# A change to a kernel

A Trainium2 kernel in Tile for eight cores. Each change is traced through the code before it is run; then its result is given, and at the end why.

## The inputs

From the reference program:

~~~python
kernel_name = 'mk_adaln_ffn_d1_seqx_r4_cf9f3c'
_drawn_inputs = setup_float32
def setup_float32(seed: int=0):
    np.random.seed(seed)
    _w = jnp.asarray
    def _rec_inputs():
        import jax
        import jax.numpy as jnp
        _rk = jax.random.key(0)
        x = -0.000125 + 0.9999 * jax.random.normal(jax.random.fold_in(_rk, 1), (128, 64, 256), jnp.float32)
        _lenS = 64 - jax.random.randint(jax.random.fold_in(_rk, 7), (128,), 0, max(1, 64 // 4) + 1, jnp.int32)
        _lenS2 = 64 - jax.random.randint(jax.random.fold_in(_rk, 8), (128,), 0, max(1, 64 // 4) + 1, jnp.int32)
        cond_1024 = 0.00513981 + 1.0024 * jax.random.normal(jax.random.fold_in(_rk, 11), (128, 256), jnp.float32)
        return (x, cond_1024)
    x, cond_1024 = _rec_inputs()
    def _L0_cond_setup():
        import jax, jax.numpy as jnp
        import numpy as np
        IN_FEATURES = 256
        OUT_FEATURES = 256
        BATCH = 32
        SEQ = 256
        EPS = 1e-08
        key = jax.random.key(0)
        k1, k2, k3 = jax.random.split(key, 3)
        Efou = jax.random.normal(k1, (BATCH, SEQ, IN_FEATURES), dtype=jnp.float32)
        y = jax.random.normal(k2, (BATCH, IN_FEATURES), dtype=jnp.float32)
        weight = jax.random.normal(k3, (IN_FEATURES, OUT_FEATURES), dtype=jnp.float32)
        return {'Efou': Efou, 'y': y, 'weight': weight}
    _L0_cond_all = _L0_cond_setup()
    _L0_cond_in = {k: v for k, v in _L0_cond_all.items() if k in ('weight',)}
    del _L0_cond_all
    def _L0_ffn_setup():
        import jax, jax.numpy as jnp
        import numpy as np
        TOP_K = 2
        CAP_FACTOR = 1.25
        def _gelu(x):
            return 0.5 * x * (1.0 + jnp.tanh(jnp.sqrt(2.0 / jnp.pi) * (x + 0.044715 * x ** 3)))
        key = jax.random.key(0)
        ks = jax.random.split(key, 6)
        B, S, D, F, E = (4, 512, 256, 1024, 8)
        return {'hidden_states': jax.random.normal(ks[0], (B, S, D), dtype=jnp.float32), 'wr': jax.random.normal(ks[1], (E, D), dtype=jnp.float32) * 0.02, 'w1': jax.random.normal(ks[2], (E, D, F), dtype=jnp.float32) * 0.02, 'b1': jnp.zeros((E, F), dtype=jnp.float32), 'w2': jax.random.normal(ks[3], (E, F, D), dtype=jnp.float32) * 0.02, 'b2': jnp.zeros((E, D), dtype=jnp.float32)}
    _L0_ffn_all = _L0_ffn_setup()
    _L0_ffn_in = {k: v for k, v in _L0_ffn_all.items() if k in ('wr', 'w1', 'b1', 'w2', 'b2')}
    del _L0_ffn_all
    return {'x': x, 'cond_1024': cond_1024, 'L0_cond_weight': _L0_cond_in['weight'], 'L0_ffn_wr': _L0_ffn_in['wr'], 'L0_ffn_w1': _L0_ffn_in['w1'], 'L0_ffn_b1': _L0_ffn_in['b1'], 'L0_ffn_w2': _L0_ffn_in['w2'], 'L0_ffn_b2': _L0_ffn_in['b2']}
def setup_float32(seed=0):
    import zlib
    import numpy as np
    out = dict(_drawn_inputs(seed))
    spreads = {'L0_ffn_b1': (0.0, 0.305), 'L0_ffn_b2': (0.0, 0.1)}
    factors = {}
    for name, (base, spread) in spreads.items():
        noise = np.random.default_rng([zlib.crc32(name.encode()), seed]).standard_normal(out[name].shape)
        drawn = base * np.exp(spread * noise) if base else spread * noise
        out[name] = jnp.asarray(drawn.astype(out[name].dtype))
    for name, factor in factors.items():
        out[name] = (out[name] * factor).astype(out[name].dtype)
    return out
def setup_inputs():
    return {k: jnp.asarray(v).astype(jnp.bfloat16) for k, v in setup_float32(0).items()}
~~~

## The kernel

This version passes the check below. Lines that stand in the diff are not repeated here, as marked.

~~~python
import numpy as np
import ml_dtypes
from contextlib import ExitStack
from concourse import bass, mybir
from concourse.libnrt import PhysicalAddress, get_dma_mask_from_physical, logical_to_physical_core_id
BF = mybir.dt.bfloat16
F16 = mybir.dt.float16
F32 = mybir.dt.float32
I32 = mybir.dt.int32
U16 = mybir.dt.uint16
ALU = mybir.AluOpType
# ... lines 12 to 23 stand in the diff
        "cond_1024": (("core_a", "core_b", "hbm"), None),
# ... lines 25 to 46 stand in the diff
def kernel(tc, ins, outs):
    nc = tc.nc
    out = outs[0]
    x, cond, W = ins["x"], ins["cond_1024"], ins["L0_cond_weight"]
    wr, w1, b1, w2, b2 = (ins["L0_ffn_" + n] for n in ("wr", "w1", "b1", "w2", "b2"))
    cb_np, ch_np, cf_np, low_np = _consts()
    cb_d = nc.inline_tensor(cb_np, name="cst_b")
    ch_d = nc.inline_tensor(ch_np, name="cst_h")
# ... lines 55 to 60 stand in the diff
        hp = st.enter_context(tc.sbuf_pool(name="hp", bufs=2))
# ... lines 62 to 68 stand in the diff
        lowt = cp.tile([128, 8], F32, name="lowt")
        W_sb = cp.tile([128, 2, 256], BF, name="W_sb")
        cond_sb = cp.tile([16, 256], BF, name="cond_sb")
# ... lines 72 to 151 stand in the diff
        M = cp.tile([128, 2, 16, 8], F32, name="M")
# ... lines 153 to 356 stand in the diff
                    pa0 = PhysicalAddress.from_phys(logical_to_physical_core_id(zero, arm.node_id_4),
                                                    node_id=arm.node_id_4)
                    if rank:
                        cc.remote_dma(recv_t[:, rank, hs], fin[:, hs], remote_sem=cc.sems[h], pid=pa0.pnc,
                                      routing_id=pa0.rid,
                                      dma_engine_mask=get_dma_mask_from_physical(arm.pa.phys, pa0.phys))
                    else:
                        if h == 0:
                            cc.wait_entry_barrier(synchronizes=[])
                        n = sum(get_dma_mask_from_physical(
                            logical_to_physical_core_id(zero + r, arm.node_id_4), pa0.phys).bit_count()
                            for r in range(1, 8))
                        cc.wait_inc(cc.sems[h], n, acquire=[recv_t[:, r, hs] for r in range(1, 8)])
# ... lines 370 to 372 stand in the diff
~~~

## The check

Each version is built for the chip and then run in the instruction-level simulator with its race detector on. The run must end, and the outputs must be finite and agree with the reference within bounds. A version can fail by a data race, a semaphore race, a deadlock, NaN or inf, wrong values, a read of memory that it has not written, or a refusal by the build. The simulator fills memory that was never written with NaN and refuses most reads of bytes that still belong to an earlier tile. Tile gives a tile its slot at its first write; tiles of one tag take their slots in the order in which the code first writes them, while other ready work may be reordered; a deadlock over slots is found when the kernel is built. The race detector takes semaphore waits and drains, with what follows from them, as order. Queue order serves between TensorE's matmuls and transposes, except in the row-tile case below; on another engine it does not order a compute instruction's write after an earlier compute instruction's read, whatever the distance. It also counts as data races, when nothing orders them, two engines on one PSUM bank and 32-partition quadrant, reads included; two matmuls from different row tiles of one tiling mode into one bank and quadrant; and two Pool instructions in which different Q7 cores both read or both write the same 16 partitions, the cores being counted from each operand's start partition. A wait on an engine's compute instruction covers its earlier compute instructions. Most reads of SBUF or PSUM bytes last written under another tensor's name are refused, padding included.

## Change 1, to the kernel above

~~~diff
--- before.py
+++ after.py
@@ -12,12 +12,15 @@
 ACTF = mybir.ActivationFunctionType
 AX = mybir.AxisListType
 ET = mybir.EngineType
-NTB = 8
 NE = 8
-CAP = 320
+NG = 2
+GT = 4
+GTOK = GT * 128
+CAP = 192
 CC = CAP // 16
 GCAP = 2560
-EST = 2048
+EST = 512
+CALLS = [(0, 1), (1, 5), (5, 8)]
 def input_shard_spec():
     return {
         "x": (("core_a", "core_b", "hbm"), None, None),
@@ -25,22 +28,20 @@
     }
 def _consts():
     p = np.arange(128)
-    ident = np.eye(128, dtype=np.float32)
-    cb = ident.astype(ml_dtypes.bfloat16)
+    cb = np.eye(128, dtype=np.float32).astype(ml_dtypes.bfloat16)
     tri = (p[:, None] < p[None, :]).astype(np.float16)
     ones = np.ones((128, 128), np.float16)
     io16 = np.tile(np.arange(16), (128, 1)).astype(np.float16)
     ior = (np.arange(NE)[:, None] * (EST // 16) + np.arange(CC)[None, :]).reshape(1, -1)
     ior = np.tile(ior, (128, 1)).astype(np.float16)
-    wgt = np.tile(8 - np.arange(8), (128, 1)).astype(np.float16)
     rep = (p[:, None] == p[None, :] % 16).astype(np.float16)
-    ch = np.concatenate([tri, ones, io16, ior, wgt, rep], 1)
+    io8 = np.tile(np.arange(8), (128, 1)).astype(np.float16)
+    eb = np.tile(np.tile(np.arange(8) * EST, GT), (128, 1)).astype(np.float16)
+    val = (np.arange(GT)[None, :] * 128 + p[:, None]).astype(np.float16)
+    ch = np.concatenate([tri, ones, io16, ior, rep, io8, eb, val], 1)
     same = (p[:, None] % 16 == p[None, :] % 16).astype(np.float32)
-    val = (2 * (np.arange(8)[None, :] * 128 + p[:, None])).astype(np.float32)
-    dm = (2 * (p[:, None] // 16 == np.arange(8)[None, :])).astype(np.float32)
-    eb = np.tile(np.arange(8) * EST, (128, 1)).astype(np.float32)
-    ey = np.tile(np.arange(8) * CAP, (128, 1)).astype(np.float32)
-    cf = np.concatenate([same, val, dm, eb, ey], 1)
+    dm = (p[:, None] // 16 == np.arange(8)[None, :]).astype(np.float32)
+    cf = np.concatenate([same, dm], 1)
     low = (np.arange(8)[None, :] < np.arange(8)[:, None]).astype(np.float32)
     low = np.tile(low[:, None, :], (1, 128, 1))
     return cb, ch, cf, low
@@ -55,6 +56,7 @@
     cf_d = nc.inline_tensor(cf_np, name="cst_f")
     low_d = nc.inline_tensor(low_np, name="cst_low")
     pid = nc.sync.partition_id()
+    groups = [list(range(8))]
     with ExitStack() as st:
         cp = st.enter_context(tc.sbuf_pool(name="cp", bufs=1))
         wp = st.enter_context(tc.sbuf_pool(name="wp", bufs=1))
@@ -62,7 +64,7 @@
         gp = st.enter_context(tc.sbuf_pool(name="gp", bufs=1))
         ps = st.enter_context(tc.psum_pool(name="ps", bufs=3))
         xf = x[:, :, :].flatten_outer_dims()
-        x_sb = cp.tile([128, NTB, 256], BF, name="x_sb")
+        x_sb = cp.tile([128, 8, 256], BF, name="x_sb")
         cbt = cp.tile([128, 128], BF, name="cbt")
         cht = cp.tile(list(ch_np.shape), F16, name="cht")
         cft = cp.tile(list(cf_np.shape), F32, name="cft")
@@ -72,80 +74,87 @@
         wr_sb = cp.tile([8, 256], BF, name="wr_sb")
         b1_sb = cp.tile([64, 128], BF, name="b1_sb")
         b2_sb = cp.tile([16, 128], BF, name="b2_sb")
+        b2r = cp.tile([1, NE, 256], BF, name="b2r")
         w1_sb = [wp.tile([128, 2, 1024], BF, name=f"w1_{e}") for e in range(NE)]
         w2_sb = [wp.tile([128, 8, 256], BF, name=f"w2_{e}") for e in range(NE)]
+        dum = cp.tile([128, 2], F32, name="dum")
+        eps = cp.tile([128, 1], F32, name="eps")
+        nc.vector.memset(eps[:], 1e-8)
+        nc.scalar.activation(dum[:, 0:1], eps[:], ACTF.Sqrt)
+        xv = xf.rearrange("(t p) d -> p t d", p=128)
         nc.sync.dma_start(out=cond_sb[:], in_=cond[:, :])
-        nc.scalar.dma_start(out=W_sb[:], in_=W[:, :].rearrange("(c p) o -> p c o", p=128))
-        nc.sync.dma_start(out=cbt[:], in_=cb_d[:, :])
+        nc.scalar.dma_start(out=cbt[:], in_=cb_d[:, :])
+        nc.sync.dma_start(out=W_sb[:], in_=W[:, :].rearrange("(c p) o -> p c o", p=128))
         nc.scalar.dma_start(out=wr_sb[:], in_=wr[:, :])
-        xv = xf.rearrange("(t p) d -> p t d", p=128)
         nc.sync.dma_start(out=x_sb[:, 0:4], in_=xv[:, 0:4])
-        nc.scalar.dma_start(out=x_sb[:, 4:8], in_=xv[:, 4:8])
-        nc.sync.dma_start(out=cht[:], in_=ch_d[:, :])
-        nc.scalar.dma_start(out=cft[:], in_=cf_d[:, :])
+        nc.scalar.dma_start(out=cht[:], in_=ch_d[:, :])
+        nc.sync.dma_start(out=x_sb[:, 4:8], in_=xv[:, 4:8])
         nc.sync.dma_start(out=b1_sb[:], in_=b1[:, :].rearrange("e (f p) -> (e f) p", p=128))
+        nc.sync.dma_start(out=w1_sb[0][:], in_=w1[0, :, :].rearrange("(c p) f -> p c f", p=128))
+        nc.sync.dma_start(out=w2_sb[0][:], in_=w2[0, :, :].rearrange("(c p) d -> p c d", p=128))
+        nc.sync.dma_start(out=cft[:], in_=cf_d[:, :])
         nc.sync.dma_start(out=b2_sb[:], in_=b2[:, :].rearrange("e (c p) -> (e c) p", p=128))
         nc.sync.dma_start(out=lowt[:], in_=low_d[bass.ds(pid, 1), :, :].rearrange("o p r -> (o p) r"))
-        for e in range(NE):
+        for e in range(1, NE):
             nc.sync.dma_start(out=w1_sb[e][:], in_=w1[e, :, :].rearrange("(c p) f -> p c f", p=128))
             nc.sync.dma_start(out=w2_sb[e][:], in_=w2[e, :, :].rearrange("(c p) d -> p c d", p=128))
+        nc.sync.dma_start(out=b2r[:], in_=b2[:, :].flatten().unsqueeze(0).rearrange("o (e d) -> o e d", e=NE))
         ident = cbt[:, :]
-        tri = cht[:, 0:128]
-        ones = cht[:, 128:256]
-        io16 = cht[:, 256:272]
-        ior = cht[:, 272:272 + NE * CC]
-        wgt = cht[:, 272 + NE * CC:280 + NE * CC]
-        rep = cht[0:16, 280 + NE * CC:408 + NE * CC]
-        same = cft[:, 0:128]
-        val = cft[:, 128:136]
-        dm = cft[:, 136:144]
-        eb = cft[:, 144:152]
-        ey = cft[:, 152:160]
+        o = 0
+        cc_ap = {}
+        for nm, w in (("tri", 128), ("ones", 128), ("io16", 16), ("ior", NE * CC), ("rep", 128), ("io8", 8),
+                      ("eb", 8 * GT), ("val", GT)):
+            cc_ap[nm] = cht[:, o:o + w]
+            o += w
+        tri, ones, io16, ior, io8 = (cc_ap[k] for k in ("tri", "ones", "io16", "ior", "io8"))
+        rep = cc_ap["rep"][0:16, :]
+        same, dm = cft[:, 0:128], cft[:, 128:136]
         def pt(shape, dt, nm):
             return ps.tile(shape, dt, name=nm, tag="a")
-        WT = cp.tile([128, 2, 256], BF, name="WT")
-        W2f = cp.tile([128, 2, 256], F32, name="W2f")
         cps = pt([128, 2, 16], BF, "cps")
         for c in range(2):
             nc.tensor.transpose(cps[:, c, :], cond_sb[:, c * 128:(c + 1) * 128], cbt[0:16, 0:16])
         ys = cp.tile([128, 2, 16], F32, name="ys")
+        ysb = cp.tile([128, 2, 16], BF, name="ysb")
+        ys2 = cp.tile([128, 2, 16], F32, name="ys2")
         nc.vector.tensor_scalar_mul(ys[:], cps[:], 1.0 / 16.0)
-        ys2 = cp.tile([128, 2, 16], F32, name="ys2")
         nc.vector.tensor_mul(ys2[:], ys[:], ys[:])
+        nc.gpsimd.tensor_copy(ysb[:], ys[:])
+        W2f = cp.tile([128, 2, 256], F32, name="W2f")
         nc.scalar.square(W2f[:], W_sb[:])
-        wps = pt([128, 2, 256], BF, "wps")
-        for oc in range(2):
-            for ic in range(2):
-                nc.tensor.transpose(wps[:, oc, ic * 128:(ic + 1) * 128], W_sb[:, ic, oc * 128:(oc + 1) * 128], ident)
-        nc.vector.tensor_copy(WT[:], wps[:])
-        rps = pt([128, 2, 8], BF, "rps")
-        for c in range(2):
-            nc.tensor.transpose(rps[:, c, :], wr_sb[:, c * 128:(c + 1) * 128], cbt[0:8, 0:8])
-        wrT = cp.tile([128, 2, 8], F32, name="wrT")
-        nc.vector.tensor_copy(wrT[:], rps[:])
         dps = pt([128, 2, 16], F32, "dps")
         for oc in range(2):
             for ic in range(2):
                 nc.tensor.matmul(dps[:, oc, :], lhsT=W2f[:, ic, oc * 128:(oc + 1) * 128], rhs=ys2[:, ic, :],
                                  start=ic == 0, stop=ic == 1)
         dsq = cp.tile([128, 2, 16], F32, name="dsq")
-        eps = cp.tile([128, 1], F32, name="eps")
-        nc.vector.memset(eps[:], 1e-8)
         nc.scalar.activation(dsq[:], dps[:], ACTF.Sqrt, bias=eps[:])
+        nc.scalar.activation(dum[:, 1:2], dsq[:, 0, 0:1], ACTF.Gelu_apprx_tanh)
         d = cp.tile([128, 2, 16], F32, name="d")
         nc.vector.reciprocal(d[:], dsq[:])
+        rps = pt([128, 2, 8], BF, "rps")
+        for c in range(2):
+            nc.tensor.transpose(rps[:, c, :], wr_sb[:, c * 128:(c + 1) * 128], cbt[0:8, 0:8])
+        wrT = cp.tile([128, 2, 8], F32, name="wrT")
+        nc.vector.tensor_copy(wrT[:], rps[:])
+        wps = pt([128, 2, 256], BF, "wps")
+        for oc in range(2):
+            for ic in range(2):
+                nc.tensor.transpose(wps[:, oc, ic * 128:(ic + 1) * 128], W_sb[:, ic, oc * 128:(oc + 1) * 128], ident)
+        WT = cp.tile([128, 2, 256], BF, name="WT")
+        nc.vector.tensor_copy(WT[:], wps[:])
         A = cp.tile([128, 2, 16, 8], F32, name="A")
         Ah = cp.tile([128, 2, 16, 8], BF, name="Ah")
         Al = cp.tile([128, 2, 16, 8], BF, name="Al")
         nc.vector.tensor_mul(A[:], d[:].unsqueeze(3).to_broadcast([128, 2, 16, 8]),
                              wrT[:].unsqueeze(2).to_broadcast([128, 2, 16, 8]))
-        nc.vector.tensor_copy(Ah[:], A[:])
+        nc.scalar.copy(Ah[:], A[:])
         nc.vector.tensor_sub(Al[:], A[:], Ah[:])
         mps = pt([128, 2, 16, 8], F32, "mps")
         for ic in range(2):
             k = 0
-            for oc in range(2):
-                for a in (Ah, Al):
+            for a in (Ah, Al):
+                for oc in range(2):
                     nc.tensor.matmul(mps[:, ic], lhsT=WT[:, oc, ic * 128:(ic + 1) * 128], rhs=a[:, oc],
                                      start=k == 0, stop=k == 3)
                     k += 1
@@ -153,204 +162,306 @@
         Mh = cp.tile([128, 2, 16, 8], BF, name="Mh")
         Ml = cp.tile([128, 2, 16, 8], BF, name="Ml")
         nc.vector.tensor_mul(M[:], mps[:], ys[:].unsqueeze(3).to_broadcast([128, 2, 16, 8]))
-        nc.vector.tensor_copy(Mh[:], M[:])
+        nc.scalar.copy(Mh[:], M[:])
         nc.vector.tensor_sub(Ml[:], M[:], Mh[:])
-        xT = cp.tile([128, 2, 1024], BF, name="xT")
-        xs = cp.tile([128, 2, 1024], BF, name="xs")
-        for c in range(2):
-            xps = pt([128, 1024], BF, "xps")
-            for tb in range(NTB):
-                nc.tensor.transpose(xps[:, tb * 128:(tb + 1) * 128], x_sb[:, tb, c * 128:(c + 1) * 128], ident)
-            nc.scalar.copy(xT[:, c, :], xps[:])
-            nc.vector.tensor_mul(xs[:, c, :].rearrange("p (b s) -> p b s", b=16),
-                                 xps[:].rearrange("p (b s) -> p b s", b=16),
-                                 ys[:, c, :].unsqueeze(2).to_broadcast([128, 16, 64]))
-        lps = pt([128, NTB, 16], F32, "lps")
-        for tb in range(NTB):
-            k = 0
+        class Grp:
+            pass
+        gs = [Grp() for _ in range(NG)]
+        BE = [128, GT, NE]
+        BK = [128, 2, GT, NE]
+        def xprep(g):
+            s = gs[g]
+            s.xT = cp.tile([128, 2, GTOK], BF, name=f"xT{g}")
+            s.xs = cp.tile([128, 2, GTOK], BF, name=f"xs{g}")
+            nb = GTOK // 64
             for c in range(2):
+                xps = pt([128, GTOK], BF, "xps")
+                for t in range(GT):
+                    nc.tensor.transpose(xps[:, t * 128:(t + 1) * 128], x_sb[:, g * GT + t, c * 128:(c + 1) * 128],
+                                        ident)
+                nc.scalar.copy(s.xT[:, c, :], xps[:])
+                nc.gpsimd.tensor_mul(s.xs[:, c, :].rearrange("p (b s) -> p b s", b=nb),
+                                     s.xT[:, c, :].rearrange("p (b s) -> p b s", b=nb),
+                                     ysb[:, c, g * nb:(g + 1) * nb].unsqueeze(2).to_broadcast([128, nb, 64]))
+        def xmod(g):
+            s = gs[g]
+            nb = GTOK // 64
+            s.xm = gp.tile([128, GTOK, 2], BF, name=f"xm{g}")
+            for oc in range(2):
+                mp = pt([128, GTOK], F32, "mp")
+                for ic in range(2):
+                    nc.tensor.matmul(mp[:], lhsT=W_sb[:, ic, oc * 128:(oc + 1) * 128], rhs=s.xs[:, ic, :],
+                                     start=ic == 0, stop=ic == 1)
+                nc.vector.tensor_mul(
+                    s.xm[:, :, oc].rearrange("p (b s) -> p b s", b=nb),
+                    mp[:].rearrange("p (b s) -> p b s", b=nb),
+                    d[:, oc, g * nb:(g + 1) * nb].unsqueeze(2).to_broadcast([128, nb, 64]))
+        def route(g):
+            s = gs[g]
+            lps = pt([128, GT, 16], F32, "lps")
+            for t in range(GT):
+                tb = g * GT + t
+                k = 0
                 for m in (Mh, Ml):
-                    nc.tensor.matmul(lps[:, tb, :], lhsT=xT[:, c, tb * 128:(tb + 1) * 128],
-                                     rhs=m[:, c, 2 * tb:2 * tb + 2, :].rearrange("p b e -> p (b e)"),
-                                     start=k == 0, stop=k == 3)
-                    k += 1
-        B88 = [128, NTB, NE]
-        lg = cp.tile(B88, F32, name="lg")
-        nc.vector.tensor_copy(lg[0:64], lps[0:64, :, 0:8])
-        nc.vector.tensor_copy(lg[64:128], lps[64:128, :, 8:16])
-        mx = cp.tile([128, 2, NTB], F32, name="mx")
-        oh = cp.tile([128, 2, NTB, NE], F16, name="oh")
-        sc = cp.tile(B88, F16, name="sc")
-        fi = cp.tile([128, NTB], F16, name="fi")
-        lg2 = cp.tile(B88, F32, name="lg2")
-        wb = wgt.unsqueeze(1).to_broadcast(B88)
-        cur = lg
-        for k in range(2):
-            nc.vector.reduce_max(mx[:, k, :], cur[:], axis=AX.X)
-            nc.vector.tensor_tensor(sc[:], cur[:], mx[:, k, :].unsqueeze(2).to_broadcast(B88), op=ALU.is_ge)
-            nc.vector.tensor_mul(sc[:], sc[:], wb)
-            nc.vector.reduce_max(fi[:], sc[:], axis=AX.X)
-            nc.vector.tensor_tensor(oh[:, k], wb, fi[:].unsqueeze(2).to_broadcast(B88), op=ALU.is_equal)
-            if k == 0:
-                nc.vector.scalar_tensor_tensor(lg2[:], oh[:, 0], -3.0e38, lg[:], op0=ALU.mult, op1=ALU.add)
-                cur = lg2
-        mask = cp.tile([128, NTB + 1, NE], F16, name="mask")
-        nc.vector.memset(mask[:, NTB, :], 0.0)
-        nc.vector.tensor_add(mask[:, 0:NTB, :], oh[:, 0], oh[:, 1])
-        pps = pt([128, NTB + 1, NE], F32, "pps")
-        nc.tensor.matmul(pps[:].rearrange("p t e -> p (t e)"), lhsT=tri, rhs=mask[:].rearrange("p t e -> p (t e)"),
-                         start=True, stop=False)
-        for tb in range(NTB):
-            n = NTB - tb
-            nc.tensor.matmul(pps[:, tb + 1:NTB + 1, :], lhsT=ones,
-                             rhs=mask[:, tb, :].unsqueeze(1).to_broadcast([128, n, NE]),
-                             start=False, stop=tb == NTB - 1)
-        B2 = [128, 2, NTB, NE]
-        pos = cp.tile([128, NTB + 1, NE], F32, name="pos")
-        nc.vector.tensor_copy(pos[:], pps[:])
-        code = cp.tile(B88, F32, name="code")
-        nc.vector.tensor_add(code[:], pos[:, 0:NTB], eb.unsqueeze(1).to_broadcast(B88))
-        t2 = cp.tile(B2, F32, name="t2")
-        nc.vector.tensor_mul(t2[:], oh[:], code[:].unsqueeze(1).to_broadcast(B2))
-        codek = cp.tile([128, 16], F32, name="codek")
-        nc.vector.reduce_sum(codek[:], t2[:].rearrange("p k t e -> p (k t) e"), axis=AX.X)
-        ci = cp.tile([128, 16], I32, name="ci")
-        nc.vector.tensor_copy(ci[:], codek[:])
-        cq = cp.tile([128, 16], I32, name="cq")
-        cc_ = cp.tile([128, 16], I32, name="cc_")
-        nc.vector.tensor_single_scalar(cc_[:], ci[:], 4, op=ALU.arith_shift_right)
-        nc.vector.tensor_single_scalar(cq[:], ci[:], 15, op=ALU.bitwise_and)
-        L = cp.tile([128, 2, NTB, 16], F16, name="L")
-        Lf = L[:].rearrange("p k t q -> p (k t) q")
-        nc.vector.tensor_tensor(Lf, io16.unsqueeze(1).to_broadcast([128, 16, 16]),
-                                cq[:].unsqueeze(2).to_broadcast([128, 16, 16]), op=ALU.is_equal)
-        for k in range(2):
-            nc.vector.tensor_mul(L[:, k], L[:, k], val.unsqueeze(2).to_broadcast([128, NTB, 16]))
-        R = cp.tile([128, 16, NE * CC], F16, name="R")
-        for g in range(4):
-            sl = slice(g * 4, g * 4 + 4)
-            nc.vector.tensor_tensor(R[:, sl], ior.unsqueeze(1).to_broadcast([128, 4, NE * CC]),
-                                    cc_[:, sl].unsqueeze(2).to_broadcast([128, 4, NE * CC]), op=ALU.is_equal)
-        ips16 = pt([16, NE * CC], F32, "ips16")
-        for j in range(16):
-            nc.tensor.matmul(ips16[:], lhsT=Lf[:, j, :], rhs=R[:, j, :], start=j == 0, stop=j == 15)
-        i16 = cp.tile([16, NE * CC], F16, name="i16")
-        nc.vector.tensor_copy(i16[:], ips16[:])
-        ips = pt([128, NE * CC], F32, "ips")
-        nc.tensor.matmul(ips[:], lhsT=rep, rhs=i16[:], start=True, stop=True)
-        idx = cp.tile([128, NE * CC], U16, name="idx")
-        nc.vector.tensor_copy(idx[:], ips[:])
-        xm = gp.tile([128, 1024, 2], BF, name="xm")
-        for h in range(2):
-            for oc in range(2):
-                mp = pt([128, 512], F32, "mp")
-                for ic in range(2):
-                    nc.tensor.matmul(mp[:], lhsT=W_sb[:, ic, oc * 128:(oc + 1) * 128],
-                                     rhs=xs[:, ic, h * 512:(h + 1) * 512], start=ic == 0, stop=ic == 1)
-                nc.vector.tensor_mul(
-                    xm[:, h * 512:(h + 1) * 512, oc].rearrange("p (b s) -> p b s", b=8),
-                    mp[:].rearrange("p (b s) -> p b s", b=8),
-                    d[:, oc, h * 8:(h + 1) * 8].unsqueeze(2).to_broadcast([128, 8, 64]))
+                    for c in range(2):
+                        nc.tensor.matmul(lps[:, t, :], lhsT=s.xT[:, c, t * 128:(t + 1) * 128],
+                                         rhs=m[:, c, 2 * tb:2 * tb + 2, :].rearrange("p b e -> p (b e)"),
+                                         start=k == 0, stop=k == 3)
+                        k += 1
+            lg = cp.tile(BE, F32, name=f"lg{g}")
+            nc.vector.tensor_copy(lg[0:64], lps[0:64, :, 0:8])
+            nc.scalar.copy(lg[64:128], lps[64:128, :, 8:16])
+            s.v8 = cp.tile(BE, F32, name=f"v8{g}")
+            s.i8 = cp.tile(BE, U16, name=f"i8{g}")
+            for t in range(GT):
+                nc.vector.max(s.v8[:, t, :], lg[:, t, :])
+            for t in range(GT):
+                nc.vector.max_index(s.i8[:, t, :], s.v8[:, t, :], lg[:, t, :])
+            s.ik = s.i8[:, :, 0:2].rearrange("p t k -> p k t")
+            s.oh = cp.tile(BK, F16, name=f"oh{g}")
+            nc.vector.tensor_tensor(s.oh[:], io8.unsqueeze(1).unsqueeze(1).to_broadcast(BK),
+                                    s.ik.unsqueeze(3).to_broadcast(BK), op=ALU.is_equal)
+            mask = cp.tile([128, GT + 1, NE], F16, name=f"mask{g}")
+            nc.gpsimd.memset(mask[:, GT, :], 0.0)
+            nc.vector.tensor_add(mask[:, 0:GT, :], s.oh[:, 0], s.oh[:, 1])
+            pps = pt([128, GT + 1, NE], F32, "pps")
+            pf = pps[:].rearrange("p t e -> p (t e)")
+            mf = mask[:].rearrange("p t e -> p (t e)")
+            nc.tensor.matmul(pf, lhsT=tri, rhs=mf, start=True, stop=False)
+            nc.tensor.matmul(pf[:, 0:GT * NE], lhsT=ones[0:1, :], rhs=cc_ap["eb"][0:1, :], start=False, stop=False)
+            for t in range(GT):
+                n = GT - t
+                nc.tensor.matmul(pps[:, t + 1:GT + 1, :], lhsT=ones,
+                                 rhs=mask[:, t, :].unsqueeze(1).to_broadcast([128, n, NE]),
+                                 start=False, stop=t == GT - 1)
+            s.tot = cp.tile([128, NE], F32, name=f"tot{g}")
+            t2 = cp.tile(BK, F32, name=f"t2{g}")
+            nc.vector.tensor_mul(t2[:], s.oh[:], pps[:, 0:GT].unsqueeze(1).to_broadcast(BK))
+            s.ci = cp.tile([128, 2 * GT], I32, name=f"ci{g}")
+            with nc.allow_low_precision("integers below 2^24"):
+                nc.vector.reduce_sum(s.ci[:], t2[:].rearrange("p k t e -> p (k t) e"), axis=AX.X)
+            cq = cp.tile([128, 2 * GT], I32, name=f"cq{g}")
+            c4 = cp.tile([128, 2 * GT], I32, name=f"c4{g}")
+            nc.vector.tensor_single_scalar(c4[:], s.ci[:], 4, op=ALU.arith_shift_right)
+            nc.vector.tensor_single_scalar(cq[:], s.ci[:], 15, op=ALU.bitwise_and)
+            L = cp.tile([128, 2, GT, 16], F16, name=f"L{g}")
+            Lf = L[:].rearrange("p k t q -> p (k t) q")
+            R = cp.tile([128, 2 * GT, NE * CC], F16, name=f"R{g}")
+            nc.gpsimd.tensor_tensor(Lf, io16.unsqueeze(1).to_broadcast([128, 2 * GT, 16]),
+                                    cq[:].unsqueeze(2).to_broadcast([128, 2 * GT, 16]), op=ALU.is_equal)
+            nc.gpsimd.tensor_mul(L[:], L[:], cc_ap["val"].unsqueeze(1).unsqueeze(3).to_broadcast([128, 2, GT, 16]))
+            for h in range(2):
+                sl = slice(h * GT, h * GT + GT)
+                nc.vector.tensor_tensor(R[:, sl], ior.unsqueeze(1).to_broadcast([128, GT, NE * CC]),
+                                        c4[:, sl].unsqueeze(2).to_broadcast([128, GT, NE * CC]), op=ALU.is_equal)
+            ip1 = pt([16, NE * CC], F32, "ip1")
+            for j in range(2 * GT):
+                nc.tensor.matmul(ip1[:], lhsT=Lf[:, j, :], rhs=R[:, j, :], start=j == 0, stop=j == 2 * GT - 1)
+            i16 = cp.tile([16, NE * CC], F16, name=f"i16{g}")
+            nc.vector.tensor_copy(i16[:], ip1[:])
+            ip2 = pt([128, NE * CC], F32, "ip2")
+            nc.tensor.matmul(ip2[:], lhsT=rep, rhs=i16[:], start=True, stop=True)
+            s.idx = cp.tile([128, NE * CC], U16, name=f"idx{g}")
+            nc.vector.tensor_copy(s.idx[:], ip2[:])
+            nc.vector.tensor_copy(s.tot[:], pps[:, GT, :])
+            s.cnt = cp.tile([1, NE], I32, name=f"cnt{g}")
+            nc.vector.tensor_scalar(s.cnt[:], s.tot[0:1, :], 1.0, float(CAP), op0=ALU.max, op1=ALU.min)
+            _, vals = nc.values_load_multi_w_load_instructions(
+                s.cnt[:], engines=[ET.PE, ET.Activation, ET.DVE], min_val=1, max_val=CAP,
+                skip_runtime_bounds_check_because="clamped above")
+            s.regs = []
+            for eng, per in ((nc.tensor, 2), (nc.scalar, 1), (nc.vector, 2)):
+                base = g * NE * per
+                hs = [[eng.shape_register(base + e * per + j) for j in range(per)] for e in range(NE)]
+                flat = [(hs[e][j], [(j + 1, vals[e]), (1, 1), (1, 1), (1, 1)]) for e in range(NE) for j in range(per)]
+                for i in range(0, len(flat), 4):
+                    eng.move_shape([a for a, _ in flat[i:i + 4]], [b for _, b in flat[i:i + 4]])
+                s.regs.append(hs)
+        def dispatch(g):
+            s = gs[g]
+            s.xg = []
+            xmv = s.xm[:].rearrange("p t c -> p (t c)").bitcast(F32)
+            for a, b in CALLS:
+                n = (b - a) * CAP
+                t = gp.tile([128, n, 2], BF, name=f"xg{g}_{a}")
+                nc.gpsimd.indirect_copy(out=t[:].rearrange("p t c -> p (t c)").bitcast(F32), data=xmv,
+                                        idxs=s.idx[:, a * CC:b * CC], i_know_this_is_slow=True)
+                for e in range(a, b):
+                    s.xg.append(t[:, (e - a) * CAP:(e - a + 1) * CAP, :])
+        def lists(g):
+            s = gs[g]
+            ikf = cp.tile([128, 2, GT], F32, name=f"ikf{g}")
+            s.pk = cp.tile([128, 2, GT], F32, name=f"pk{g}")
+            sy = cp.tile([128, 2, GT], F32, name=f"sy{g}")
+            civ = s.ci[:].rearrange("p (k t) -> p k t", k=2)
+            nc.vector.tensor_copy(ikf[:], s.ik)
+            nc.vector.scalar_tensor_tensor(s.pk[:], ikf[:], -float(EST), civ, op0=ALU.mult, op1=ALU.add)
+            nc.vector.scalar_tensor_tensor(sy[:], ikf[:], float(CAP - EST), civ, op0=ALU.mult, op1=ALU.add)
+            nc.vector.tensor_scalar_min(sy[:], sy[:], float(NE * CAP - 1))
+            rc = cp.tile([128, GT, 2, 8], F32, name=f"rc{g}")
+            for k in range(2):
+                nc.vector.tensor_mul(rc[:, :, k, :], sy[:, k, :].unsqueeze(2).to_broadcast([128, GT, 8]),
+                                     dm.unsqueeze(1).to_broadcast([128, GT, 8]))
+            jps = pt([128, GT * 16], F32, "jps")
+            nc.tensor.matmul(jps[:], lhsT=same, rhs=rc[:].rearrange("p t k c -> p (t k c)"), start=True, stop=True)
+            s.idy = cp.tile([128, 2, 40], U16, name=f"idy{g}")
+            nc.gpsimd.memset(s.idy[:], 0)
+            nc.vector.tensor_copy(s.idy[:, :, 0:32], jps[:].rearrange("p (h c) -> p h c", h=2))
+        def allcounts():
+            mine = cp.tile([128, NE], F32, name="mine")
+            every = cp.tile([128, 8, NE], F32, name="every")
+            nc.vector.tensor_add(mine[:], gs[0].tot[:], gs[1].tot[:])
+            with tc.collective(replica_groups=groups, shared_outs=[every[:]], sems=1) as cc:
+                (recv,) = cc.sems
+                inc = cc.remote_dma_broadcast_einops(every[:], mine[:], remote_sem=recv, repeat="R p f -> S p R f")
+                cc.wait_inc(recv, inc, acquire=[every[:]])
+            ew = cp.tile([128, 8, NE], F32, name="ew")
+            nc.vector.tensor_mul(ew[:], every[:], lowt[:].unsqueeze(2).to_broadcast([128, 8, NE]))
+            gs[0].base = cp.tile([128, NE], F32, name="base0")
+            nc.vector.reduce_sum(gs[0].base[:], ew[:].rearrange("p r e -> p e r"), axis=AX.X)
+            gs[1].base = cp.tile([128, NE], F32, name="base1")
+            nc.vector.tensor_add(gs[1].base[:], gs[0].base[:], gs[0].tot[:])
+        def gates(g):
+            s = gs[g]
+            t3 = cp.tile(BK, F32, name=f"t3{g}")
+            nc.vector.tensor_mul(t3[:], s.oh[:], s.base[:].unsqueeze(1).unsqueeze(1).to_broadcast(BK))
+            gpk = cp.tile([128, 2, GT], F32, name=f"gpk{g}")
+            nc.vector.reduce_sum(gpk[:].rearrange("p k t -> p (k t)"), t3[:].rearrange("p k t e -> p (k t) e"),
+                                 axis=AX.X)
+            nc.vector.tensor_add(gpk[:], gpk[:], s.pk[:])
+            z = cp.tile([128, GT], F32, name=f"z{g}")
+            nc.vector.tensor_sub(z[:], s.v8[:, :, 0], s.v8[:, :, 1])
+            th = cp.tile([128, GT], F32, name=f"th{g}")
+            nc.scalar.activation(th[:], z[:], ACTF.Tanh, scale=0.5)
+            s.g = cp.tile([128, 2, GT], F32, name=f"g{g}")
+            s.gm = cp.tile([128, 2, GT], F32, name=f"gm{g}")
+            nc.vector.tensor_scalar(s.g[:, 0], th[:], 0.5, 0.5, op0=ALU.mult, op1=ALU.add)
+            nc.vector.tensor_scalar(s.g[:, 1], th[:], -0.5, 0.5, op0=ALU.mult, op1=ALU.add)
+            nc.vector.scalar_tensor_tensor(s.g[:], gpk[:], float(GCAP), s.g[:], op0=ALU.is_lt, op1=ALU.mult)
+            nc.vector.scalar_tensor_tensor(s.gm[:], s.pk[:], float(CAP), s.g[:], op0=ALU.is_lt, op1=ALU.mult)
+        def up(g, e):
+            s = gs[g]
+            rp, ra, rv = s.regs
+            ht = hp.tile([128, 8, CAP], BF, name="ht", tag="ht", bufs=3)
+            s.ht[e] = ht
+            for f in range(8):
+                hps = ps.tile([128, CAP], F32, name="hps", tag="h", bufs=3)
+                for c in range(2):
+                    nc.tensor.matmul(hps[:].shape_from_register(rp[e][0]),
+                                     lhsT=w1_sb[e][:, c, f * 128:(f + 1) * 128],
+                                     rhs=s.xg[e][:, :, c].shape_from_register(rp[e][1]), start=c == 0, stop=c == 1)
+                nc.scalar.activation(ht[:, f, :].shape_from_register(ra[e][0]),
+                                     hps[:].shape_from_register(ra[e][0]), ACTF.Gelu_apprx_tanh,
+                                     bias=bT[:, e * 8 + f:e * 8 + f + 1])
+        def down(g, e):
+            s = gs[g]
+            rp, ra, rv = s.regs
+            ht = s.ht.pop(e)
+            for c in range(2):
+                yps = ps.tile([128, CAP], F32, name="yps", tag="y", bufs=2)
+                for f in range(8):
+                    nc.tensor.matmul(yps[:].shape_from_register(rp[e][0]),
+                                     lhsT=w2_sb[e][:, f, c * 128:(c + 1) * 128],
+                                     rhs=ht[:, f, :].shape_from_register(rp[e][0]), start=f == 0, stop=f == 7)
+                nc.vector.tensor_scalar_add(s.yT[:, e * CAP:(e + 1) * CAP, c].shape_from_register(rv[e][1]),
+                                            yps[:].shape_from_register(rv[e][0]),
+                                            bT[:, 64 + e * 2 + c:65 + e * 2 + c])
+        def ffn(g, e0, e1):
+            s = gs[g]
+            if e0 == 0:
+                s.ht = {}
+                up(g, 0)
+            for e in range(e0, e1):
+                if e + 1 < NE:
+                    up(g, e + 1)
+                down(g, e)
+        def combine(g):
+            s = gs[g]
+            yv = s.yT[:].rearrange("p t c -> p (t c)").bitcast(F32)
+            for h in range(2):
+                t_ = gp.tile([128, 516, 2], BF, name=f"yg{g}{h}")
+                nc.gpsimd.indirect_copy(out=t_[:].rearrange("p t c -> p (t c)").bitcast(F32), data=yv,
+                                        idxs=s.idy[:, h, 0:33], i_know_this_is_slow=True)
+                for q in range(2):
+                    t = h * 2 + q
+                    tb = g * GT + t
+                    ops = pt([128, 2, 256], F32, "ops")
+                    for k in range(2):
+                        for c in range(2):
+                            b = (q * 2 + k) * 128
+                            nc.tensor.matmul(ops[:, k, c * 128:(c + 1) * 128], lhsT=t_[:, b:b + 128, c],
+                                             rhs=ident, start=True, stop=True)
+                    a1 = hp.tile([128, 256], F32, name="a1", tag="a1", bufs=3)
+                    nc.vector.scalar_tensor_tensor(a1[:], ops[:, 0], s.gm[:, 0, t:t + 1], x_sb[:, tb, :],
+                                                   op0=ALU.mult, op1=ALU.add)
+                    nc.vector.scalar_tensor_tensor(fin[:, tb, :], ops[:, 1], s.gm[:, 1, t:t + 1], a1[:],
+                                                   op0=ALU.mult, op1=ALU.add)
+        def dense_overflow():
+            for g in range(NG):
+                s = gs[g]
+                gd = cp.tile([128, 2, GT], F32, name=f"gd{g}")
+                nc.vector.tensor_sub(gd[:], s.g[:], s.gm[:])
+                tv = cp.tile(BK, F32, name=f"tv{g}")
+                nc.vector.tensor_mul(tv[:], s.oh[:], gd[:].unsqueeze(3).to_broadcast(BK))
+                gv = cp.tile(BE, F32, name=f"gv{g}")
+                nc.vector.tensor_add(gv[:], tv[:, 0], tv[:, 1])
+                for e in range(NE):
+                    hd = hp.tile([128, 8, GTOK], BF, name="hd", tag="hd", bufs=1)
+                    for f in range(8):
+                        hps = pt([128, GTOK], F32, "hdp")
+                        for c in range(2):
+                            nc.tensor.matmul(hps[:], lhsT=w1_sb[e][:, c, f * 128:(f + 1) * 128], rhs=s.xm[:, :, c],
+                                             start=c == 0, stop=c == 1)
+                        nc.scalar.activation(hd[:, f, :], hps[:], ACTF.Gelu_apprx_tanh,
+                                             bias=bT[:, e * 8 + f:e * 8 + f + 1])
+                    for t in range(GT):
+                        yd = pt([128, 256], F32, "yd")
+                        for f in range(8):
+                            nc.tensor.matmul(yd[:], lhsT=hd[:, f, t * 128:(t + 1) * 128], rhs=w2_sb[e][:, f, :],
+                                             start=f == 0, stop=False)
+                        nc.tensor.matmul(yd[:], lhsT=oneb[:], rhs=b2r[:, e, :], start=False, stop=True)
+                        tb = g * GT + t
+                        nc.vector.scalar_tensor_tensor(x_sb[:, tb, :], yd[:], gv[:, t, e:e + 1], x_sb[:, tb, :],
+                                                       op0=ALU.mult, op1=ALU.add)
+        xprep(0)
+        route(0)
+        xmod(0)
+        dispatch(0)
         bps = pt([128, 80], BF, "bps")
         nc.tensor.transpose(bps[:, 0:64], b1_sb[:], cbt[0:64, 0:64])
         nc.tensor.transpose(bps[:, 64:80], b2_sb[:], cbt[0:16, 0:16])
         bT = cp.tile([128, 80], F32, name="bT")
         nc.vector.tensor_copy(bT[:], bps[:])
-        mine = cp.tile([128, NE], F32, name="mine")
-        every = cp.tile([128, 8, NE], F32, name="every")
-        nc.vector.tensor_copy(mine[:], pos[:, NTB, :])
-        groups = [list(range(8))]
-        with tc.collective(replica_groups=groups, shared_outs=[every[:]], sems=1) as cc:
-            (recv,) = cc.sems
-            inc = cc.remote_dma_broadcast_einops(every[:], mine[:], remote_sem=recv, repeat="R p f -> S p R f")
-            cc.wait_inc(recv, inc, acquire=[every[:]])
-        ew = cp.tile([128, 8, NE], F32, name="ew")
-        nc.vector.tensor_mul(ew[:], every[:], lowt[:].unsqueeze(2).to_broadcast([128, 8, NE]))
-        base = cp.tile([128, NE], F32, name="base")
-        nc.vector.reduce_sum(base[:], ew[:].rearrange("p r e -> p e r"), axis=AX.X)
-        gpos = cp.tile(B88, F32, name="gpos")
-        nc.vector.tensor_add(gpos[:], pos[:, 0:NTB], base[:].unsqueeze(1).to_broadcast(B88))
-        t3 = cp.tile(B2, F32, name="t3")
-        nc.vector.tensor_mul(t3[:], oh[:], gpos[:].unsqueeze(1).to_broadcast(B2))
-        gpk = cp.tile([128, 2, NTB], F32, name="gpk")
-        nc.vector.reduce_sum(gpk[:].rearrange("p k t -> p (k t)"), t3[:].rearrange("p k t e -> p (k t) e"), axis=AX.X)
-        z = cp.tile([128, NTB], F32, name="z")
-        nc.vector.tensor_sub(z[:], mx[:, 0], mx[:, 1])
-        th = cp.tile([128, NTB], F32, name="th")
-        nc.scalar.activation(th[:], z[:], ACTF.Tanh, scale=0.5)
-        g = cp.tile([128, 2, NTB], F32, name="g")
-        nc.vector.tensor_scalar(g[:, 0], th[:], 0.5, 0.5, op0=ALU.mult, op1=ALU.add)
-        nc.vector.tensor_scalar(g[:, 1], th[:], -0.5, 0.5, op0=ALU.mult, op1=ALU.add)
-        nc.vector.scalar_tensor_tensor(g[:], gpk[:], float(GCAP), g[:], op0=ALU.is_lt, op1=ALU.mult)
-        sy = cp.tile(B88, F32, name="sy")
-        nc.vector.tensor_scalar_min(sy[:], pos[:, 0:NTB], float(CAP - 1))
-        nc.vector.tensor_add(sy[:], sy[:], ey.unsqueeze(1).to_broadcast(B88))
-        t4 = cp.tile(B2, F32, name="t4")
-        nc.vector.tensor_mul(t4[:], oh[:], sy[:].unsqueeze(1).to_broadcast(B2))
-        syk = cp.tile([128, 16], F32, name="syk")
-        nc.vector.reduce_sum(syk[:], t4[:].rearrange("p k t e -> p (k t) e"), axis=AX.X)
-        rc = cp.tile([128, 16, 8], F32, name="rc")
-        nc.vector.tensor_mul(rc[:], syk[:].unsqueeze(2).to_broadcast([128, 16, 8]),
-                             dm.unsqueeze(1).to_broadcast([128, 16, 8]))
-        jps = pt([128, 128], F32, "jps")
-        nc.tensor.matmul(jps[:], lhsT=same, rhs=rc[:].rearrange("p k c -> p (k c)"), start=True, stop=True)
-        idy = cp.tile([128, 2, 64], U16, name="idy")
-        nc.vector.tensor_copy(idy[:].rearrange("p k c -> p (k c)"), jps[:])
-        yT = gp.tile([128, NE * CAP, 2], BF, name="yT")
-        xg = [gp.tile([128, CAP, 2], BF, name=f"xg{e}") for e in range(NE)]
-        for e in range(NE):
-            nc.gpsimd.indirect_copy(out=xg[e][:], data=xm[:], idxs=idx[:, e * CC:(e + 1) * CC],
-                                    i_know_this_is_slow=True)
-        hts = {}
-        def up(e):
-            ht = hp.tile([128, 8, CAP], BF, name="ht")
-            hts[e] = ht
-            for f in range(8):
-                hps = ps.tile([128, CAP], F32, name="hps", tag="h", bufs=3)
-                for c in range(2):
-                    nc.tensor.matmul(hps[:], lhsT=w1_sb[e][:, c, f * 128:(f + 1) * 128], rhs=xg[e][:, :, c],
-                                     start=c == 0, stop=c == 1)
-                nc.scalar.activation(ht[:, f, :], hps[:], ACTF.Gelu_apprx_tanh,
-                                     bias=bT[:, e * 8 + f:e * 8 + f + 1])
-        def down(e):
-            ht = hts.pop(e)
-            for c in range(2):
-                yps = ps.tile([128, CAP], F32, name="yps", tag="y", bufs=2)
-                for f in range(8):
-                    nc.tensor.matmul(yps[:], lhsT=w2_sb[e][:, f, c * 128:(c + 1) * 128], rhs=ht[:, f, :],
-                                     start=f == 0, stop=f == 7)
-                nc.vector.tensor_scalar_add(yT[:, e * CAP:(e + 1) * CAP, c], yps[:],
-                                            bT[:, 64 + e * 2 + c:65 + e * 2 + c])
-        up(0)
-        for e in range(NE):
-            if e + 1 < NE:
-                up(e + 1)
-            down(e)
-        fin = gp.tile([128, NTB, 256], BF, name="fin")
-        recv_t = gp.tile([128, 8, NTB, 256], BF, name="recv_t")
-        ov = out[:, :, :].flatten_outer_dims().rearrange("(r t p) d -> p r t d", r=8, t=NTB)
-        for h in range(2):
-            yg = []
-            for k in range(2):
-                t = gp.tile([128, 512, 2], BF, name=f"yg{h}{k}")
-                nc.gpsimd.indirect_copy(out=t[:], data=yT[:], idxs=idy[:, k, h * 32:(h + 1) * 32],
-                                        i_know_this_is_slow=True)
-                yg.append(t)
-            for q in range(4):
-                tb = h * 4 + q
-                ops = pt([128, 2, 256], F32, "ops")
-                for k in range(2):
-                    for c in range(2):
-                        nc.tensor.matmul(ops[:, k, c * 128:(c + 1) * 128], lhsT=yg[k][:, q * 128:(q + 1) * 128, c],
-                                         rhs=ident, start=True, stop=True)
-                a1 = hp.tile([128, 256], F32, name="a1", tag="a1", bufs=3)
-                nc.vector.scalar_tensor_tensor(a1[:], ops[:, 0], g[:, 0, tb:tb + 1], x_sb[:, tb, :],
-                                               op0=ALU.mult, op1=ALU.add)
-                nc.vector.scalar_tensor_tensor(fin[:, tb, :], ops[:, 1], g[:, 1, tb:tb + 1], a1[:],
-                                               op0=ALU.mult, op1=ALU.add)
-        with tc.collective(replica_groups=groups, shared_outs=[recv_t[:]], sems=2) as cc:
-            for h in range(2):
-                hs = slice(h * 4, h * 4 + 4)
+        oneb = cp.tile([1, 128], BF, name="oneb")
+        nc.gpsimd.memset(oneb[:], 1.0)
+        for g in range(NG):
+            gs[g].yT = gp.tile([128, NE * CAP, 2], BF, name=f"yT{g}")
+            nc.gpsimd.memset(gs[g].yT[:], 0.0)
+        xprep(1)
+        route(1)
+        xmod(1)
+        dispatch(1)
+        allcounts()
+        for g in range(NG):
+            lists(g)
+            gates(g)
+        mxc = cp.tile([1, NE], F32, name="mxc")
+        nc.vector.tensor_max(mxc[:], gs[0].tot[0:1, :], gs[1].tot[0:1, :])
+        mxi = cp.tile([1, 1], I32, name="mxi")
+        with nc.allow_low_precision("integers below 2^24"):
+            nc.vector.reduce_max(mxi[:], mxc[:], axis=AX.X)
+        ffn(0, 0, NE)
+        mxv = nc.values_load(mxi[:], engines=[ET.PE, ET.Activation, ET.DVE], min_val=0, max_val=GTOK,
+                             skip_runtime_bounds_check_because="a count of tokens")
+        with tc.If(mxv > CAP, preferred_fallthrough_block=False):
+            dense_overflow()
+        fin = gp.tile([128, 8, 256], BF, name="fin")
+        recv_t = gp.tile([128, 8, 8, 256], BF, name="recv_t")
+        ov = out[:, :, :].flatten_outer_dims().rearrange("(r t p) d -> p r t d", r=8, t=8)
+        pieces = [(0, 4), (4, 6), (6, 8)]
+        with tc.collective(replica_groups=groups, shared_outs=[recv_t[:]], sems=len(pieces)) as cc:
+            def send(h):
+                hs = slice(*pieces[h])
                 for arm in tc.SwitchCoreId([ET.Pool, ET.SP]):
                     rank = arm.logical % 8
                     zero = arm.logical - rank
@@ -370,3 +481,10 @@
                         nc.sync.dma_start(out=ov[:, 0, hs], in_=fin[:, hs])
                         for r in range(1, 8):
                             nc.sync.dma_start(out=ov[:, r, hs], in_=recv_t[:, r, hs])
+            combine(0)
+            ffn(1, 0, 4)
+            send(0)
+            ffn(1, 4, NE)
+            combine(1)
+            send(1)
+            send(2)
~~~

### Trace

1. The diff, in order.
 - Constants: two groups of 512 tokens, CAP 192, CC 12, EST 512, three gather calls.
 - `_consts`: `cht` gains `io8`, `eb`, `val` and loses `wgt`; `cft` keeps `same` and `dm`, and the factor 2 goes.
 - Loads reordered; `b2r`, `dum`, early `eps` added.
 - Conditioning: `ysb` on Pool, `Ah` and `Mh` copies on ScalarE.
 - `xprep`, `xmod`, `route`, `dispatch` per group; top two by `max`/`max_index`; shape registers from counts.
 - `lists`, `allcounts`, `gates`, `up`/`down` with register shapes, `combine`, `dense_overflow` in an `If`.
 - Tail: three semaphores, sends between parts of the second FFN.

2. Constant columns. Widths are 128, 128, 16, 96, 128, 8, 32, 4, in the order of both the concatenation and the slicing loop. `rep` is cut to rows 0 to 15. `eb` is the expert offset repeated over four t, the (t e) order of `pf`. Its largest value, 3584, is a multiple of 512 and exact in fp16. These agree.

3. Are positions right? `pf` gets `tri` with start=True over all 40 columns, then `ones[0:1]` times `eb` on columns 0 to 31, then the running totals. Trip t=0 adds mask 0 to columns t=1..4, t=3 only to t=4. Column block 4 gets no `eb`, so `tot` is the plain count. Only the first matmul clears written-bits, so the rest add. Does the K=1 matmul conflict as another row tile? It starts at row 0, as the full-height ones do, and it is a different tiling mode, so the named row-tile collision does not apply.

4. Codes: `ci` = pos + 512e. `c4` = 32e + pos//16 and `ior` = 32e + 0..11, so pos 191 matches column 11 and pos 192 matches none. A position is at most 511, so no expert spills into the next. Empty slots sum to 0, hence token 0; `idx` is fully written.

5. Does dropping the factor 2 break the gather? The old view had two bf16 per index and doubled values. Now `xmv` is `xm` bitcast to fp32, 512 elements per partition, and `val` runs 0 to 511. Call (1,5) makes 768 outputs from 48 columns of 16 indices. In `combine`, 516 outputs use 33 columns; four indices come from column 32, which the `idy` memset to 0 wrote. Consistent.

6. Return order. `rc` is (t, k, c); column t·16 + k·8 + c, split in two, gives (q, k, c). Output number is (q·2+k)·128 + 16c + p%16, and `b = (q * 2 + k) * 128`. `sy` = ik·192 + pos, clamped to 1535. An overflowing slot reads a neighbour's finite row with `gm` zero.

7. Is anything unwritten read under dynamic shapes? `hps`, `ht` and `yps` are written and read with the same count register value per expert; `[0]` has step 1 and `[1]` step 2, fitting `xg[:, :, c]` and `yT[..., c]`. Both `yT` tiles are memset on Pool before any DVE write, and `combine` reads all 1536 pairs. The count is clamped to 1..192. Group bases of shape registers are 0 and 16 (PE, DVE), 0 and 8 (ACT), so nothing is rewritten. The capacity of the shape-register file is not visible in the printed lines.

8. Precision: is `ysb` lossy? `ys` is bf16 cond times 1/16, a power of two, so bf16 holds it exactly. Routing uses `xT` with `Mh` and `Ml`, still split. `max_index` yields the first two indices directly, and `is_equal` with `io8` rebuilds the one-hots.

9. PSUM slots. Tags a, h, y take 3+3+2 = 8 banks; largest tile 512 fp32, one bank. In `route`, `pps` stays live until `s.tot` is copied, after `ip2`. Live up to then: `pps` with `ip1`, then `pps` with `ip2`, two slots at a time, and `ip2` does not wait on `pps`. The next `mp` waits for readers already able to run. No cycle. `ht` has three slots and at most two live: up(0), up(1), down(0), up(2). `ffn(1, 4, NE)` takes over `ht[4]`, made by up(4) on the earlier call's trip e=3. `hd` with one slot is freed by its own `yd` matmuls.

10. SBUF: weights 65,536 bytes; constants and conditioning about 21,000; two groups about 27,000 each; `hp` 9,216 + 3,072 + 8,192; `fin` 4,096 and `recv_t` 32,768. About 197,000 against the roughly 208 KiB usable that the Trainium skill's SBUF page gives. That is over 5 KiB clear.

11. Engine legality. Pool work reads only SBUF: `xs` from `xT` rather than from `xps`, `Lf` from `io16` and `cq`. Every Pool operand starts at partition 0, so the core mapping is equal. DVE: `t2` takes only `pps` from PSUM, the final multiply-adds only `ops`; one PSUM input each, as the skill's PSUM page requires. Two-SBUF-input instructions start in one quadrant. `lg` is filled by DVE (0:64) and ScalarE (64:128): different quadrants of the bank. The int32 sums and maxima sit inside `allow_low_precision`.

12. Global positions: `base1 = base0 + tot0`, and `gpk` adds the in-group position `pk`. Order of tokens holds. If a count exceeds 192, the block adds the dropped gated rows into `x_sb` before any `combine` reads it; `gd` is `g` minus `gm`, and the bias row comes from `oneb` and `b2r`, both written earlier. Its engines are PE, ACT and DVE, those the value was loaded on.

13. Tail. Do the three pieces mix increments? Each has `cc.sems[h]` and its own slice 0:4, 4:6, 6:8; n counts the seven senders per piece. Rank 0's Pool waits in send(0) before `combine(1)`; the peers' first sends depend on `combine(0)` of their own and on nothing behind that wait, so they arrive. `combine(0)` writes `fin` 0:4 before piece 0; `combine(1)` writes 4:8 before pieces 1 and 2. No wait cycle shows.

14. Weighing. No certain fault was found. The riskiest new access is the gather of all of `yT` after count-limited writes, closed by the two `memset(gs[g].yT[:], 0.0)`. Next are the shape-register uses, each set from a clamped count; a builder limit there is not visible. The forecast is a pass, with a build refusal as the residual risk.

Verdict before the run: it passes the check (chance of passing: 75 in 100).

### Result

The version was refused by the build.

~~~text
AssertionError: tensor_tensor on nc.gpsimd: is_equal with in0 dt.float16, in1 dt.int32 and out dt.float16 has no Pool-engine datapath: with a floating-point out the Pool engine runs only pow, or add, subtract and mult on floating-point inputs (neuron-cc: NCC_IBIR766 "the Pool engine only supports pow/add/subtract/mult for float TensorTensor", or NCC_IXCG966 / NCC_IXCG083 when in0 is a 32- or 64-bit integer); use nc.vector.tensor_tensor
~~~

## Trying a fix

The message refuses an `is_equal` `tensor_tensor` on Pool with in0 float16, in1 int32 and out float16. In `route` that is the line writing `Lf`: in0 is `io16`, cut from the F16 tile `cht`, in1 is `cq`, an I32 tile, and out is `L`, F16. With a floating-point output Pool runs only pow, or add, subtract and mult on floating-point inputs, so the operation is outside its set. The change set this off by writing the line with `nc.gpsimd`; the earlier version ran the same comparison on VectorE. A repair is to supply an engine whose `tensor_tensor` compares these dtypes. A cast of `cq` would leave the refused operation. The other printed Pool arithmetic, `tensor_mul` on `s.xs` and on `L`, multiplies float inputs and can stay.

~~~diff
--- before.py
+++ after.py
@@ -248,5 +248,5 @@
             Lf = L[:].rearrange("p k t q -> p (k t) q")
             R = cp.tile([128, 2 * GT, NE * CC], F16, name=f"R{g}")
-            nc.gpsimd.tensor_tensor(Lf, io16.unsqueeze(1).to_broadcast([128, 2 * GT, 16]),
+            nc.vector.tensor_tensor(Lf, io16.unsqueeze(1).to_broadcast([128, 2 * GT, 16]),
                                     cq[:].unsqueeze(2).to_broadcast([128, 2 * GT, 16]), op=ALU.is_equal)
             nc.gpsimd.tensor_mul(L[:], L[:], cc_ap["val"].unsqueeze(1).unsqueeze(3).to_broadcast([128, 2, GT, 16]))
~~~

VectorE already compares the same dtypes for `R` and in the earlier version for `L`, so this refusal should go. Tile orders the Pool multiplication of `L` after the VectorE write, and no tile or space is added. The remaining risk is a second fault that the build had not reached: the shape registers, the gathers through fp32 views, or the `If` block. Those lines traced clean, which leaves a pass likelier than a failure. Chance of passing: 70 in 100.

The patched version passed the check.

The run confirms the cause: with this one comparison on VectorE the build accepts the kernel and the check passes, though the patched version was not run on a chip. The patch cures the fault for the check and adds no ordering that the same values did not need. It takes back only the move of this comparison to Pool; both Pool multiplies stay.

## Why change 1 failed

The deciding rule comes from the message: for a `tensor_tensor` with a floating-point output, Pool's accepted operations do not include a comparison, whatever the inputs. No run-time order is involved, since the refusal falls while the kernel is built. Before the change, the removed `nc.vector.tensor_tensor(Lf, ...)` with the same operation and dtypes kept these lines inside what the build accepts.

On a chip. The build refuses this version, so no program exists and nothing reaches a chip.

The trace in hindsight. Step 11 went wrong. It treated "Pool work reads only SBUF: ... `Lf` from `io16` and `cq`" as settling legality, then checked start partitions. Memory space and partitions were tested; the operation and dtypes were not. The printed lines give all of them, and the removed `nc.vector` form shows that, of engine, operation and dtypes, only the engine changed. The trace should have marked this as the open risk. Step 14 instead ranked the `yT` gather first.

Step 13 says that Rank 0's Pool waits in send(0) before `combine(1)`. `cc.wait_inc` is called there without `block_collective`, so it holds no engine; this core's later reads and writes of the acquired `recv_t` slices wait. The conclusion of no wait cycle does not need the false premise.

Step 9's conclusion on tag `a` holds: the patched version, with the same tiles and slots, shows no slot deadlock.

To carry over. When an elementwise instruction moves to the Pool engine, check its operation together with the dtypes of both inputs and the output, not only that its operands lie in SBUF. A `tensor_tensor` comparison that writes a floating-point tile is refused there, while a multiply of floating-point inputs is accepted.
